# A change to a kernel

A Trainium2 kernel in Tile for eight cores. Each change is traced through the code before it is run; then its result is given, and at the end why.

## The inputs

From the reference program:

~~~python
kernel_name = 'mk_metaformer_d1_conv_nhwc256_r4_6ef7ac'
~~~

The reference program's inputs, by name, type and shape, before any split over the cores:

~~~text
x: bfloat16 [4, 48, 48, 64]
L0_conv_W_qkv: bfloat16 [64, 192]
L0_conv_b_qkv: bfloat16 [192]
L0_conv_W_proj: bfloat16 [64, 64]
L0_conv_b_proj: bfloat16 [64]
L0_ffn_router_w: bfloat16 [8, 64]
L0_ffn_w1: bfloat16 [8, 682, 64]
L0_ffn_w2: bfloat16 [8, 64, 682]
L0_ffn_w3: bfloat16 [8, 682, 64]
~~~

## The kernel

This version passes the check below.

~~~python
import numpy as np
import ml_dtypes
import concourse.bass as bass
from concourse import mybir
F32 = mybir.dt.float32
BF = mybir.dt.bfloat16
F16 = mybir.dt.float16
U16 = mybir.dt.uint16
U32 = mybir.dt.uint32
ALU = mybir.AluOpType
ACT = mybir.ActivationFunctionType
AX = mybir.AxisListType
CAP = 168
HT = 114
NE = 8
CH = (2, 0, 1)
SCALE = 8 ** -0.5
def input_shard_spec():
    return {"x": (("core_a", "core_b"), None, None, None)}
def _consts():
    p = np.arange(128)
    inv = 1.0 / 10000.0 ** (np.arange(2) / 2.0)
    n = np.arange(64)
    d = p % 8
    pos = np.where(d[:, None] < 4, (n // 8)[None, :], (n % 8)[None, :])
    ang = pos * inv[d % 2][:, None]
    f = np.zeros((128, 0), np.float32)
    cols = {}
    def add(store, name, a):
        cols[name] = (store["w"], a.shape[1])
        store["a"].append(a)
        store["w"] += a.shape[1]
    fs = {"a": [], "w": 0}
    add(fs, "cos", np.cos(ang).astype(np.float32))
    add(fs, "sin", np.sin(ang).astype(np.float32))
    h = (p % 64) // 8
    add(fs, "hmask", (h[:, None] == np.arange(8)[None, :]).astype(np.float32))
    add(fs, "eoff", np.tile(CAP * np.arange(1, 9, dtype=np.float32)[None, :], (128, 1)))
    add(fs, "io8", np.tile(1.0 * np.arange(8, dtype=np.float32)[None, :], (128, 1)))
    add(fs, "qmask", (p[:, None] // 16 == np.arange(8)[None, :]).astype(np.float32))
    add(fs, "mhalf", np.full((128, 4), -0.5, np.float32))
    add(fs, "identf", np.eye(128, dtype=np.float32)[:, 0:9])
    bs = {"a": [], "w": 0}
    add(bs, "ident", np.eye(128))
    add(bs, "tri", 1.0 * (p[:, None] < p[None, :]))
    add(bs, "eofb", np.tile(CAP * np.arange(8)[None, :], (128, 1)))
    reg = np.where(n // 8 < 4, 0, np.where(n // 8 < 6, 1, 2))
    oh = (np.arange(3)[:, None] == reg[None, :]) * 1.0
    r1 = np.zeros((8, 128))
    r1[:3] = np.tile(oh, (1, 2))
    r2 = np.zeros((8, 512))
    r2[:3] = np.tile(-1e30 * (1 - oh), (1, 8))
    ss = {"a": [], "w": 0}
    add(ss, "noh", -np.kron(np.eye(8), np.ones((1, 64))))
    add(ss, "reg1", r1)
    add(ss, "reg2", r2)
    sa = np.concatenate(ss["a"], 1).astype(ml_dtypes.bfloat16)
    fa = np.concatenate(fs["a"], 1).astype(np.float32)
    ba = np.concatenate(bs["a"], 1).astype(ml_dtypes.bfloat16)
    io = (p[:, None] % 16 == p[None, :] % 16).astype(np.float16)
    return fa, ba, sa, io, cols
def kernel(tc, ins, outs):
    nc = tc.nc
    out = outs[0]
    fa, ba, sa, io, cols = _consts()
    sa_d = nc.inline_tensor(sa, "const_small")
    fa_d = nc.inline_tensor(fa, "const_f32")
    ba_d = nc.inline_tensor(ba, "const_bf16")
    io_d = nc.inline_tensor(io, "const_f16")
    import contextlib
    with contextlib.ExitStack() as es:
        cst = es.enter_context(tc.sbuf_pool(name="cst", bufs=1))
        wk = es.enter_context(tc.sbuf_pool(name="wk", bufs=1))
        ps = es.enter_context(tc.psum_pool(name="ps", bufs=1))
        V, A, G, T = nc.vector, nc.scalar, nc.gpsimd, nc.tensor
        SL = NE * CAP
        x = ins["x"]
        pid = nc.sync.partition_id()
        hh = pid % 2
        xf = x[0].rearrange("h w c -> (h w) c").rearrange("(t a p) c -> a p t c", a=2, p=128)
        xa = cst.tile([128, 9, 64], BF, name="xa")
        nc.sync.dma_start(out=xa[:, 6:9, :], in_=xf[bass.ds(hh, 1), :, 6:9, :].squeeze(0))
        nc.sync.dma_start(out=xa[:, 0:6, :], in_=xf[bass.ds(hh, 1), :, 0:6, :].squeeze(0))
        ba_s = cst.tile([128, ba.shape[1]], BF, name="ba_s")
        A.dma_start(out=ba_s[:], in_=ba_d[:, :])
        fa_s = cst.tile([128, fa.shape[1]], F32, name="fa_s")
        A.dma_start(out=fa_s[:], in_=fa_d[:, :])
        sa_s = cst.tile([128, sa.shape[1]], BF, name="sa_s")
        V.memset(sa_s[:], 0.0)
        A.dma_start(out=sa_s[0:8, :], in_=sa_d[:, :])
        ones = cst.tile([128, 384], BF, name="ones")
        V.memset(ones[:], 1.0)
        mxa = cst.tile([128, 3, 128], BF, name="mxa")
        V.memset(mxa[:], 0.0)
        def cf(name):
            o, w = cols[name]
            return fa_s[:, o:o + w]
        def cb(name):
            o, w = cols[name]
            return ba_s[:, o:o + w]
        def cs(name, r):
            o, w = cols[name]
            return sa_s[0:r, o:o + w]
        wqkv = cst.tile([65, 192], BF, name="wqkv")
        G.dma_start(out=wqkv[0:64, :], in_=ins["L0_conv_W_qkv"][:, :])
        G.dma_start(out=wqkv[64:65, :], in_=ins["L0_conv_b_qkv"][:].unsqueeze(0))
        wp = cst.tile([65, 64], BF, name="wp")
        G.dma_start(out=wp[0:64, :], in_=ins["L0_conv_W_proj"][:, :])
        G.dma_start(out=wp[64:65, :], in_=ins["L0_conv_b_proj"][:].unsqueeze(0))
        rw = cst.tile([8, 64], BF, name="rw")
        G.dma_start(out=rw[:], in_=ins["L0_ffn_router_w"][:, :])
        io_s = cst.tile([128, 128], F16, name="io_s")
        G.dma_start(out=io_s[:], in_=io_d[:, :])
        xr2 = x[0].rearrange("(r a) w c -> a r (w c)", a=2)
        xres = cst.tile([128, 3, 3, 64], BF, name="xres")
        for i in CH:
            r0 = 8 * i + 2
            segs = [(0, 8, r0)] if i < 2 else [(0, 6, r0), (6, 8, 0)]
            for (a, b, r) in segs:
                nc.sync.dma_start(
                    out=xres[16 * a:16 * b, i].rearrange("p s c -> p (s c)"),
                    in_=xr2[bass.ds(hh, 1), r:r + b - a, :].squeeze(0).rearrange("r (k d) -> r k d", k=16))
        wT, wtail = [], []
        WO = 16
        for t_, nm in enumerate(("L0_ffn_w1", "L0_ffn_w3")):
            t = cst.tile([128, 1, WO + 2736], BF, name=f"T{nm}")
            u = cst.tile([128, 1, 16], BF, name=f"U{nm}")
            flat = ins[nm][:, :, :].rearrange("e h c -> (e h c)")
            wf = flat[0:2728 * 128].rearrange("(r k) -> r k", k=128) if t_ == 0 else flat[64:64 + 2727 * 128].rearrange("(r k) -> r k", k=128)
            last = 2728 - t_
            V.memset(t[:, 0, WO + 2727:], 0.0)
            nc.sync.dma_start_transpose(out=t[:, :, WO:WO + 2720], in_=wf[0:2720, :])
            nc.sync.dma_start_transpose(out=u[:], in_=wf[last - 16:last, :])
            wT.append(t)
            wtail.append(u)
        fl3 = ins["L0_ffn_w3"][:, :, :].rearrange("e h c -> (e h c)")
        edge = cst.tile([128, 1], BF, name="edge")
        G.dma_start(out=edge[64:128, :], in_=fl3[0:64].unsqueeze(1))
        G.dma_start(out=edge[0:64, :], in_=fl3[5455 * 64:5456 * 64].unsqueeze(1))
        w2n = cst.tile([128, 4, 684], BF, name="w2n")
        V.memset(w2n[:, :, 682:684], 0.0)
        nc.sync.dma_start(out=w2n[:, :, 0:682], in_=ins["L0_ffn_w2"][:, :, :].rearrange("e c h -> (e c) h").rearrange("(g p) h -> p g h", p=128))
        w2T = cst.tile([HT, 6, NE, 2, 64], BF, name="w2T")
        zz = cst.tile([96, SL // 96 * 128], BF, name="zz")
        xd, xg = [], []
        for c in range(3):
            t = tc.dram_tile([SL, 128], BF, name=f"xd{c}")
            xd.append(t)
            xg.append(cst.tile([128, 1, SL], BF, name=f"xg{c}"))
        def zero_xd():
            with tc.issue_after(rs_i[-1].ins):
                G.memset(zz[:], 0.0)
            for t in xd:
                nc.sync.dma_start(out=t[:, :].rearrange("(p a) c -> p (a c)", p=96), in_=zz[:])
        def prep_w(g):
            for hf in range(2):
                tp = ps.tile([HT, 3, 128], BF, name="w2tp", tag="m0")
                for k in range(3):
                    o = 2 * HT * k + hf
                    T.transpose(tp[:, k, :], w2n[:, g, o:o + 2 * HT - 1:2], cb("ident"))
                A.copy(w2T[:, 3 * hf:3 * hf + 3, 2 * g:2 * g + 2, 0], tp[:].rearrange("p q (e c) -> p q e c", e=2))
                V.tensor_copy(w2T[:, 3 * hf:3 * hf + 3, 2 * g:2 * g + 2, 1], w2T[:, 3 * hf:3 * hf + 3, 2 * g:2 * g + 2, 0])
        wr = cst.tile([65, 128], BF, name="wr")
        wv4 = wqkv[:, 0:128].rearrange("p (a b c) -> p a b c", b=2, c=2)
        wr4 = wr[:, :].rearrange("p (a b c) -> p a b c", b=2, c=2)
        V.tensor_scalar(wr4[:, :, 0, :], wv4[:, :, 1, :], -1.0, None, ALU.mult)
        V.tensor_copy(wr4[:, :, 1, :], wv4[:, :, 0, :])
        rwx = cst.tile([9, 64], F32, name="rwx")
        rsum = cst.tile([8, 1], F32, name="rsum")
        rwT = cst.tile([64, 9], F32, name="rwT")
        rhi = cst.tile([65, 9], BF, name="rhi")
        rlo = cst.tile([65, 9], BF, name="rlo")
        wpT = cst.tile([64, 65], F32, name="wpT")
        m2f = cst.tile([65, 9], F32, name="m2f")
        mhi = cst.tile([65, 9], BF, name="mhi")
        mlo = cst.tile([65, 9], BF, name="mlo")
        def prep_router():
            V.memset(rwx[:], -1.0 / 64.0)
            V.tensor_reduce(rsum[:], rw[:], AX.X, ALU.add)
            V.tensor_scalar(rsum[:], rsum[:], -1.0 / 64.0, None, ALU.mult)
            V.tensor_scalar(rwx[0:8, :], rw[:], rsum[:], None, ALU.add)
            rt_ps = ps.tile([64, 9], F32, name="rt_ps", tag="w0")
            T.transpose(rt_ps[:], rwx[:], cf("identf")[0:9, 0:9])
            V.tensor_copy(rwT[:], rt_ps[:])
            V.tensor_copy(rhi[0:64], rwT[:])
            V.tensor_tensor(rlo[0:64], rwT[:], rhi[0:64], ALU.subtract)
            V.memset(rhi[64:65], 0.0)
            V.memset(rlo[64:65], 0.0)
            wpt_ps = ps.tile([64, 66], BF, name="wpt_ps", tag="w0")
            T.transpose(wpt_ps[:, 0:65], wp[:], cb("ident")[0:65, 0:65])
            V.tensor_copy(wpT[:], wpt_ps[:, 0:65])
            m2_ps = ps.tile([65, 9], F32, name="m2_ps", tag="w0")
            T.matmul(m2_ps[:], lhsT=wpT[:], rhs=rwT[:], start=True, stop=True)
            V.tensor_copy(m2f[:], m2_ps[:])
            V.tensor_copy(mhi[:], m2f[:])
            V.tensor_tensor(mlo[:], m2f[:], mhi[:], ALU.subtract)
        xnT, V2, QKbd, atw = [], [], [], []
        for c in range(3):
            t = cst.tile([65, 384], BF, name=f"xnT{c}")
            A.copy(t[64:65, :], ones[64:65, :])
            xnT.append(t)
            t = cst.tile([128, 3, 128], BF, name=f"QKbd{c}")
            V.memset(t[0:64, :, 64:128], 0.0)
            V.memset(t[64:128, :, 0:64], 0.0)
            QKbd.append(t)
        for c in range(3):
            t = cst.tile([128, 3, 2, 4, 2, 9], BF, name=f"V2{c}")
            V.memset(t[:], 0.0)
            V.memset(t[0:64, :, :, :, 0, 8:9], 1.0)
            V.memset(t[64:128, :, :, :, 1, 8:9], 1.0)
            V2.append(t)
            t = cst.tile([65, 384], BF, name=f"atw{c}")
            A.copy(t[64:65, :], ones[64:65, :])
            atw.append(t)
        xrTs = []
        for c in range(3):
            t = cst.tile([65, 384], BF, name=f"xrT{c}")
            A.activation(t[64:65, :], ones[64:65, :], ACT.Copy, scale=0.0)
            xrTs.append(t)
        yT = cst.tile([128, 3, NE, CAP], BF, name="yT")
        x2a = cst.tile([128, 3, 3, 64], F32, name="x2a")
        gat = cst.tile([128, 3, 2, 3], F32, name="gat")
        grw = cst.tile([128, 3, 2, 3], F32, name="grw")
        Ma = cst.tile([128, 3, 3, 8], BF, name="Ma")
        oha = cst.tile([128, 3, 2, 3, 8], F32, name="oha")
        xnda = cst.tile([128, 3, 3, 2, 64], BF, name="xnda")
        wid = cst.tile([128, 3, 24], U16, name="wid")
        mhalf = cf("mhalf")
        last_exp = []
        mt_i = []
        pe_last = []
        rs_i = []
        cnt = [0]
        def rsqrt(ci, dst, ssq, eps):
            v = wk.tile([128, 3], F32, name=f"rsv{ci}")
            V.tensor_scalar(v[:], ssq, 1.0 / 64.0, eps, ALU.mult, ALU.add)
            with tc.high_priority():
                rs_i.append(G.tensor_tensor(dst, v[:], mhalf[:, 0:3], ALU.pow))
        def chunk(ci):
            i = CH[ci]
            nt = lambda shape, dt, name: wk.tile(shape, dt, name=f"{name}{ci}")
            pt = lambda shape, dt, name, tag: ps.tile(shape, dt, name=name, tag=f"{tag}{ci}")
            xt = xa[:, 3 * i:3 * i + 3, :]
            s = nt([128, 3], F32, "ln_s")
            V.tensor_reduce(s[:], xt, AX.X, ALU.add)
            xc = nt([128, 3, 64], F32, "ln_xc")
            V.scalar_tensor_tensor(xc[:], s[:].unsqueeze(2).to_broadcast([128, 3, 64]), -1.0 / 64.0, xt, ALU.mult, ALU.add)
            sq = nt([128, 3, 64], F32, "ln_sq")
            V.tensor_tensor(sq[:], xc[:], xc[:], ALU.mult)
            ssq = nt([128, 3], F32, "ln_ssq")
            V.tensor_reduce(ssq[:], sq[:], AX.X, ALU.add)
            rs = nt([128, 3], F32, "ln_rs")
            rsqrt(ci, rs[:], ssq[:], 1e-6)
            xn = nt([128, 3, 64], BF, "xn")
            V.tensor_tensor(xn[:], xc[:], rs[:].unsqueeze(2).to_broadcast([128, 3, 64]), ALU.mult)
            yield
            tp = pt([64, 384], BF, "tp", "m")
            for j in range(3):
                T.transpose(tp[:, 128 * j:128 * j + 128], xn[:, j, :], cb("ident"))
            XT = xnT[ci]
            A.copy(XT[0:64, :], tp[:])
            XT3 = XT[:].rearrange("p (j t) -> p j t", j=3)
            t1 = nt([128, 6, 64], BF, "rope1")
            t2 = nt([128, 6, 64], BF, "rope2")
            rot = nt([128, 6, 64], BF, "rot")
            for (w, dst, tab, tg) in ((wqkv, t1, "cos", "m"), (wr, t2, "sin", "m")):
                qk = pt([128, 2, 192], F32, "qk", tg)
                for a in range(2):
                    for g in range(2):
                        T.matmul(qk[64 * g:64 * g + 64, a, :], lhsT=w[:, 64 * a:64 * a + 64],
                                 rhs=XT3[:, :, 64 * g:64 * g + 64], start=True, stop=True)
                V.tensor_tensor(dst[:], qk[:].rearrange("p a (j n) -> p (a j) n", j=3), cf(tab).unsqueeze(1).to_broadcast([128, 6, 64]), ALU.mult)
            V.tensor_tensor(rot[:], t1[:], t2[:], ALU.add)
            yield
            bd = QKbd[ci]
            for g in range(2):
                G.tensor_copy(bd[64 * g:64 * g + 64, :, 64 * g:64 * g + 64], rot[64 * g:64 * g + 64, 0:3])
            ex = nt([128, 3, 8, 64], BF, "qkex")
            hm = cf("hmask")
            for h in (7, 0, 1, 2, 6, 3, 4, 5):
                if h >= 6:
                    A.activation(ex[:, :, h, :], rot[:, 3:6], ACT.Copy, scale=hm[:, h:h + 1])
                else:
                    V.tensor_scalar(ex[:, :, h, :], rot[:, 3:6], hm[:, h:h + 1], None, ALU.mult)
            vp = pt([128, 3, 2, 4, 8], F32, "vp", "m")
            wv = wqkv[:, 128:192].rearrange("p (a b d) -> p b a d", b=2, d=8)
            for j in range(3):
                for a in range(2):
                    for b in range(2):
                        T.matmul(vp[64 * b:64 * b + 64, j, a], lhsT=XT3[:, j, 64 * a:64 * a + 64], rhs=wv[:, b], start=True, stop=True)
            v2 = V2[ci]
            for b in range(2):
                A.copy(v2[64 * b:64 * b + 64, :, :, :, b, 0:8].rearrange("p j a h d -> p (j a) h d"), vp[64 * b:64 * b + 64].rearrange("p j a h d -> p (j a) h d"))
            xrp = pt([64, 384], BF, "xrp", "m")
            for q in range(3):
                T.transpose(xrp[:, 128 * q:128 * q + 128], xres[:, i, q, :], cb("ident"))
            xrT = xrTs[ci]
            A.copy(xrT[0:64, :], xrp[:])
            yield
            pv = pt([128, 3, 4, 2, 2, 9], F32, "pv", "m")
            at = nt([128, 3, 4, 2, 8], BF, "at")
            msk = (i == 2)
            for j in range(3):
                S = ps.tile([128, 512], F32, name="S", tag=("s0", "w0", "s1", "s2")[(3 * ci + j) % 4])
                cnt[0] += 1
                T.matmul(S[:], lhsT=bd[:, j, :], rhs=ex[:, j].rearrange("p h n -> p (h n)"), start=True, stop=not msk)
                if msk:
                    T.matmul(S[:], lhsT=cs("reg1", 128), rhs=cs("reg2", 128), start=False, stop=True)
                mx = mxa[:, ci]
                V.tensor_reduce(mx[:, 0:8], S[:].rearrange("p (h n) -> p h n", h=8), AX.X, ALU.max)
                mt = ps.tile([128, 128], BF, name="mt", tag="w1")
                T.transpose(mt[:], mx, cb("ident"))
                mT = nt([128, 128], BF, "mT")
                mt_i.append(V.tensor_copy(mT[:], mt[:]))
                T.matmul(S[:], lhsT=mT[:], rhs=cs("noh", 128), start=False, stop=True, skip_group_check=True)
                Pr = nt([128, 512], BF, f"Pr{j}_")
                last_exp.append(A.activation(Pr[:], S[:], ACT.Exp, scale=SCALE))
                PT = nt([128, 4, 128], BF, f"PT{j}_")
                nc.sync.dma_start_transpose(out=PT[:], in_=Pr[:])
                yield
                for h in range(4):
                    T.matmul(pv[:, j, h].rearrange("p a b d -> p a (b d)"), lhsT=PT[:, h, :], rhs=v2[:, j, :, h].rearrange("p a b d -> p a (b d)"), start=True, stop=True)
            rec = nt([128, 12, 2, 2], F32, "rec")
            pv5 = pv[:].rearrange("p j h a b d -> p (j h) a b d")
            V.reciprocal(rec[:], pv5[:, :, :, :, 8])
            for a in range(2):
                V.tensor_tensor(at[64 * a:64 * a + 64].rearrange("p j h b d -> p (j h) b d"), pv5[64 * a:64 * a + 64, :, a, :, 0:8],
                                rec[64 * a:64 * a + 64, :, a].unsqueeze(3).to_broadcast([64, 12, 2, 8]), ALU.mult)
            atp = pt([64, 3, 2, 64], BF, "atp", "m")
            for j in range(3):
                atp_i = T.transpose(atp[:, j].rearrange("p g n -> p (g n)"), at[:, j].rearrange("p h b d -> p (h b d)"), cb("ident"))
            pe_last.append(atp_i)
            AW = atw[ci][0:64, :].rearrange("p (s w) -> p s w", s=8)
            for j in range(3):
                src = atp[:, j].rearrange("p g (s u) -> p g s u", s=8)
                for (u0, u1) in ([(0, 8)] if j < 2 else [(0, 6), (6, 8)]):
                    w0 = (16 * j + 4 + 2 * u0) % 48
                    dst = AW[:, :, w0:w0 + 2 * (u1 - u0)].rearrange("p s (u g) -> p g s u", g=2)
                    A.copy(dst, src[:, :, :, u0:u1])
            yield
            A3 = atw[ci][:].rearrange("p (t s) -> p t s", s=3)
            raw = pt([128, 3, 9], F32, "raw", "m")
            for q in range(3):
                xs = xrT[:, 128 * q:128 * q + 128]
                T.matmul(raw[:, q, :], lhsT=xs, rhs=rhi[:], start=True, stop=False)
                T.matmul(raw[:, q, :], lhsT=xs, rhs=rlo[:], start=False, stop=False)
                T.matmul(raw[:, q, :], lhsT=A3[:, :, q], rhs=mhi[:], start=False, stop=False)
                T.matmul(raw[:, q, :], lhsT=A3[:, :, q], rhs=mlo[:], start=False, stop=True)
            raws = nt([128, 3, 9], F32, "raws")
            V.tensor_copy(raws[:], raw[:])
            pr = pt([128, 3, 64], F32, "pr", "m")
            for q in range(3):
                T.matmul(pr[:, q, :], lhsT=A3[:, :, q], rhs=wp[:], start=True, stop=True)
            x2 = x2a[:, ci]
            V.tensor_tensor(x2, pr[:], xres[:, i], ALU.add)
            sq = nt([128, 3, 64], F32, "ln_sq")
            ssq = nt([128, 3], F32, "ln_ssq")
            for q in range(3):
                A.activation(sq[:, q], x2[:, q], ACT.Square, bias=raws[:, q, 8:9], accum_out=ssq[:, q:q + 1])
            rs = nt([128, 3], F32, "ln_rs")
            rsqrt(ci, rs[:], ssq[:], 1e-5)
            xc = nt([128, 3, 64], F32, "ln_xc")
            V.tensor_tensor(xc[:], x2, raws[:, :, 8:9].to_broadcast([128, 3, 64]), ALU.add)
            yield
            B8 = [128, 3, 8]
            t8 = nt([128, 3, 8], F32, "t8")
            e8 = nt([128, 3, 8], U32, "e8")
            for q in range(3):
                V.max(t8[:, q, :], raws[:, q, 0:8])
            for q in range(3):
                V.max_index(e8[:, q, :], t8[:, q, :], raws[:, q, 0:8])
            oh = oha[:, ci]
            V.tensor_tensor(oh, e8[:, :, 0:2].rearrange("p q k -> p k q").unsqueeze(3).to_broadcast([128, 2, 3, 8]),
                            cf("io8").unsqueeze(1).unsqueeze(1).to_broadcast([128, 2, 3, 8]), ALU.is_equal)
            M = Ma[:, ci]
            V.tensor_tensor(M, oh[:, 0], oh[:, 1], ALU.add)
            rk = pt([128, 3, 8], F32, "rk", "m")
            for q in range(3):
                T.matmul(rk[:, q, :], lhsT=ones[0:1, 0:128], rhs=cb("eofb")[0:1, :], start=True, stop=False)
                T.matmul(rk[:, q, :], lhsT=cb("tri"), rhs=M[:, q, :], start=False, stop=(q == 0))
                for qp in range(q):
                    T.matmul(rk[:, q, :], lhsT=ones[:, 0:128], rhs=M[:, qp, :], start=False, stop=(qp == q - 1))
            xnd = xnda[:, ci]
            V.tensor_tensor(xnd[:, :, 0, :], xc[:], rs[:].unsqueeze(2).to_broadcast([128, 3, 64]), ALU.mult)
            A.copy(xnd[:, :, 1, :], xnd[:, :, 0, :])
            B28 = [128, 2, 3, 8]
            rks = nt([128, 3, 8], F32, "rks")
            inv = nt([128, 3, 8], F32, "inv")
            V.tensor_tensor(inv[:], rk[:], cf("eoff").unsqueeze(1).to_broadcast(B8), ALU.is_ge)
            V.scalar_tensor_tensor(rks[:], inv[:], 65536.0, rk[:], ALU.mult, ALU.add)
            tt = nt(B28, F32, "tt")
            idr = nt([128, 2, 3], F32, "idr")
            V.tensor_tensor(tt[:], oh, rks[:].unsqueeze(1).to_broadcast(B28), ALU.mult)
            V.tensor_reduce(idr[:], tt[:], AX.X, ALU.add)
            iu = nt([128, 2, 3], U32, "iu")
            V.tensor_copy(iu[:], idr[:])
            yield
            scs = []
            nfree = (4, 3, 6)[ci]
            for q in range(3):
                for k in range(2):
                  with tc.issue_after(rs_i[4 + ci].ins) if len(scs) >= nfree else contextlib.nullcontext():
                    sc = G.indirect_dma_start(xd[ci][:, :], bass.IndirectOffsetOnAxis(ap=iu[:, k, q:q + 1], axis=0),
                                              xnd[:, q].rearrange("p a c -> p (a c)"), None, oob_is_err=False)
                    for o in scs:
                        tc.declare_no_dep(sc.ins, o.ins, reason="disjoint rows")
                    scs.append(sc)
            xt_i = nc.sync.dma_start_transpose(out=xg[ci][:], in_=xd[ci][:, :])
            for o in scs:
                tc.add_manual_dep(xt_i.ins, o.ins.name, mybir.DependencyInfo(mybir.DependencyClass.Sync, mybir.DependencyReason.DATA), reason="gather after all scatters")
            yield
            d9 = nt([128, 3, 9], F32, "d9")
            V.tensor_tensor(d9[:, :, 0:8], raws[:, :, 0:8], t8[:, :, 0:1].to_broadcast(B8), ALU.subtract)
            V.tensor_tensor(d9[:, :, 8], t8[:, :, 1], t8[:, :, 0], ALU.subtract)
            V.tensor_tensor(d9[:], d9[:], rs[:].unsqueeze(2).to_broadcast([128, 3, 9]), ALU.mult)
            th = nt([128, 3, 9], F32, "th")
            A.activation(th[:], d9[:], ACT.Tanh, scale=0.5)
            z = nt([128, 3, 9], F32, "z")
            V.tensor_scalar(z[:], th[:], -1.0, 1.0, ALU.mult, ALU.add)
            V.reciprocal(z[:], z[:])
            V.scalar_tensor_tensor(z[:], th[:], 1.0, z[:], ALU.add, ALU.mult)
            Z = nt([128, 3], F32, "Z")
            V.tensor_reduce(Z[:], z[:, :, 0:8], AX.X, ALU.add)
            den = nt([128, 3], F32, "den")
            V.scalar_tensor_tensor(den[:], Z[:], 1e-9, z[:, :, 8], ALU.mult, ALU.add)
            V.tensor_scalar(den[:], den[:], 1.0, None, ALU.add)
            gt = grw[:, ci]
            V.reciprocal(gt[:, 0, :], den[:])
            V.tensor_tensor(gt[:, 1, :], gt[:, 0, :], z[:, :, 8], ALU.mult)
            val = nt([128, 2, 3], F32, "val")
            V.tensor_scalar(val[:], idr[:], 60000.0, None, ALU.is_lt)
            V.tensor_tensor(gat[:, ci], gt, val[:], ALU.mult)
            idx = nt([128, 2, 3], F32, "idx")
            V.tensor_scalar(idx[:], idr[:], float(SL - 1), None, ALU.min)
            D = nt([128, 6, 8], F16, "D")
            V.tensor_tensor(D[:], idx[:].rearrange("p k s -> p (k s)").unsqueeze(2).to_broadcast([128, 6, 8]), cf("qmask").unsqueeze(1).to_broadcast([128, 6, 8]), ALU.mult)
            for k in range(2):
                wps = pt([128, 24], F32, "wps", "m")
                T.matmul(wps[:], lhsT=io_s[:], rhs=D[:, 3 * k:3 * k + 3, :].rearrange("p a b -> p (a b)"), start=True, stop=True)
                V.tensor_copy(wid[64 * k:64 * k + 64, ci, :], wps[64 * k:64 * k + 64, :])
            yield
        def tails():
            for t_, (u, t) in enumerate(zip(wtail, wT)):
                with tc.issue_after(last_exp[0].ins):
                    A.copy(t[:, 0, WO + 2720:WO + 2728 - t_], u[:, 0, 8 + t_:16])
            with tc.issue_after(last_exp[0].ins):
                A.copy(wT[1][64:128, 0, WO - 1:WO], edge[64:128, :])
            with tc.issue_after(last_exp[0].ins):
                A.copy(wT[1][0:64, 0, WO + 2727:WO + 2728], edge[0:64, :])
        HB = [("w0", "w1"), ("s0", "s1"), ("m1", "m2")]
        yps = {}
        def ffn_h(c, e, hf):
            hb = HB[(2 * (NE * c + e) + hf) % 3]
            h1 = ps.tile([HT, 3, CAP], F32, name="h1", tag=hb[0])
            h3 = ps.tile([HT, 3, CAP], F32, name="h3", tag=hb[1])
            for m in range(3):
                r = WO + 341 * e + HT * m
                for (hp, w, p) in ((h1, wT[0], hf), (h3, wT[1], 1 - hf)):
                    lo = 64 * p
                    rr = r - (1 if (hp is h3 and hf == 0) else 0)
                    T.matmul(hp[:, m, :], lhsT=w[lo:lo + 64, 0, rr:rr + HT], rhs=xg[c][lo:lo + 64, 0, e * CAP:(e + 1) * CAP], start=True, stop=True)
            hs_t = wk.tile([HT, 3, CAP], BF, name="hsil", bufs=4)
            hh_t = wk.tile([HT, 3, CAP], BF, name="hprod", bufs=4)
            with tc.issue_after(last_exp[-1].ins):
                A.activation(hs_t[:], h1[:], ACT.Silu)
            V.tensor_tensor(hh_t[:], hs_t[:], h3[:], ALU.mult)
            return hh_t
        def ytag():
            cnt[0] += 1
            return ("m0", "s2")[cnt[0] % 2]
        def ffn_y(c, e, hf, ht):
            if e % 3 == 0 and hf == 0:
                yps[c] = ps.tile([128, 3, CAP], F32, name="yp", tag=ytag())
            yp = yps[c]
            for m in range(3):
                T.matmul(yp[:, e % 3, :], lhsT=w2T[:, 3 * hf + m, e].rearrange("p d c -> p (d c)"),
                         rhs=ht[:, m, :], start=(hf == 0 and m == 0), stop=(hf == 1 and m == 2))
            if hf == 1 and (e % 3 == 2 or e == NE - 1):
                eb = e - e % 3
                A.copy(yT[:, c, eb:e + 1, :], yp[:, 0:e + 1 - eb, :])
        obs = []
        def combine(ci):
            g = wk.tile([128, 384], BF, name="yg", bufs=2)
            G.indirect_copy(g[:], yT[:, ci].rearrange("p e c -> p (e c)"), wid[:, ci, :], True)
            pab = ps.tile([128, 3, 2, 64], F32, name="pab", tag=ytag())
            o1 = wk.tile([128, 3, 64], F32, name="o1", bufs=2)
            ob = cst.tile([128, 3, 64], BF, name=f"ob{ci}")
            for q in range(3):
                T.matmul(pab[:, q].rearrange("p k c -> p (k c)"), lhsT=g[:, 128 * q:128 * q + 128], rhs=cb("ident"), start=True, stop=True)
            for q in range(3):
                V.scalar_tensor_tensor(o1[:, q, :], pab[:, q, 0], gat[:, ci, 0, q:q + 1], x2a[:, ci, q, :], ALU.mult, ALU.add)
            for q in range(3):
                V.scalar_tensor_tensor(ob[:, q, :], pab[:, q, 1], gat[:, ci, 1, q:q + 1], o1[:, q, :], ALU.mult, ALU.add)
            obs.append(ob)
        def spill_flag():
            ct = ps.tile([1, 24], F32, name="ct", tag=ytag())
            for q in range(3):
                T.matmul(ct[:].rearrange("p (c e) -> p c e", c=3), lhsT=ones[:, 0:1], rhs=Ma[:, :, q, :], start=(q == 0), stop=(q == 2))
            cm = cst.tile([1, 1], F32, name="cm")
            V.tensor_reduce(cm[:], ct[:], AX.X, ALU.max)
            ci_ = cst.tile([1, 1], mybir.dt.int32, name="cmi")
            V.tensor_copy(ci_[:], cm[:])
            return ci_
        def spill_fix():
            sx = cst.tile([128, 384], BF, name="sx")
            go = cst.tile([128, 2, 3, 8], F32, name="sgo")
            dg = cst.tile([128, 2, 3], F32, name="sdg")
            with tc.For_i(0, 3) as ci:
                xnd = xnda[:, bass.ds(ci, 1)].squeeze(1)
                sp = ps.tile([128, 384], BF, name="spx", tag="w0")
                for q in range(3):
                    T.transpose(sp[:, 128 * q:128 * q + 128], xnd[:, q].rearrange("p a c -> p (a c)"), cb("ident"))
                A.copy(sx[:], sp[:])
                V.tensor_tensor(dg[:], grw[:, bass.ds(ci, 1)].squeeze(1), gat[:, bass.ds(ci, 1)].squeeze(1), ALU.subtract)
                V.tensor_tensor(go[:], oha[:, bass.ds(ci, 1)].squeeze(1), dg[:].unsqueeze(3).to_broadcast([128, 2, 3, 8]), ALU.mult)
                V.tensor_tensor(go[:, 0], go[:, 0], go[:, 1], ALU.add)
                with tc.For_i(0, NE) as e:
                    hp = []
                    wst = wk.tile([128, 2, 342], BF, name="wst")
                    for t, w in enumerate(wT):
                        V.tensor_copy(wst[0:64, t], w[0:64, 0, bass.ds(WO + 341 * e, 342)])
                        V.tensor_copy(wst[64:128, t], w[64:128, 0, bass.ds(WO - t + 341 * e, 342)])
                    w2st = wk.tile([HT, 6, 64], BF, name="w2st")
                    V.tensor_copy(w2st[:], w2T[:, :, bass.ds(e, 1), 0, :].squeeze(2))
                    for m in range(6):
                        r = HT * (m % 3)
                        pr2 = []
                        for t, w in enumerate(wT):
                            lo = 64 * ((m // 3) ^ t)
                            h = ps.tile([HT, 384], F32, name=f"sh{t}", tag=HB[m % 3][t])
                            T.matmul(h[:], lhsT=wst[lo:lo + 64, t, r:r + HT], rhs=sx[lo:lo + 64, :], start=True, stop=True)
                            pr2.append(h)
                        u = wk.tile([HT, 384], BF, name="shs", bufs=2)
                        A.activation(u[:], pr2[0][:], ACT.Silu)
                        v = wk.tile([HT, 384], BF, name="shp", bufs=6)
                        V.tensor_tensor(v[:], u[:], pr2[1][:], ALU.mult)
                        hp.append(v)
                    y = ps.tile([128, 3, 64], F32, name="sy", tag="m0")
                    for q in range(3):
                        for m in range(6):
                            T.matmul(y[:, q], lhsT=hp[m][:, 128 * q:128 * q + 128], rhs=w2st[:, m], start=(m == 0), stop=(m == 5))
                    x2 = x2a[:, bass.ds(ci, 1)].squeeze(1)
                    t3 = wk.tile([128, 3, 64], F32, name="st3")
                    V.tensor_tensor(t3[:], y[:], go[:, 0, :, bass.ds(e, 1)].to_broadcast([128, 3, 64]), ALU.mult)
                    V.tensor_tensor(x2, x2, t3[:], ALU.add)
        gens = [chunk(ci) for ci in range(3)]
        def run(ci, n):
            for _ in range(n):
                next(gens[ci], None)
        run(0, 1)
        run(1, 1)
        run(2, 1)
        zero_xd()
        run(0, 5)
        run(1, 5)
        with tc.issue_after(mt_i[4].ins):
            prep_router()
        run(2, 5)
        run(0, 3)
        run(1, 2)
        run(0, 1)
        run(1, 1)
        tails()
        for g in range(4):
            prep_w(g)
        run(2, 2)
        run(1, 1)
        run(2, 2)
        seq = [(c, e) for c in range(3) for e in range(NE)]
        halves = [(c, e, hf) for (c, e) in seq for hf in range(2)]
        done = {}
        nh = 0
        warm = ps.tile([128, 512], F32, name="warm", tag="s2")
        for _ in range(60):
            with tc.issue_after(pe_last[2].ins):
                T.matmul(warm[:, 0:128], lhsT=ones[:, 0:128], rhs=cb("ident"), start=True, stop=True)
        N = len(halves)
        def ffn(n0, n1):
            with tc.manual_schedule(engines={mybir.EngineType.PE}):
                for n in range(n0, n1):
                    if n < N:
                        done[n] = ffn_h(*halves[n])
                    for m in ([n - 4, n - 3] if n >= 4 and n % 2 == 0 else []):
                        c, e, hf = halves[m]
                        ffn_y(c, e, hf, done[m])
                        if c > 0 and e == 2 and hf == 1:
                            combine(c - 1)
        KIF = 2 * NE + 3
        ffn(0, 6)
        cmi = spill_flag()
        over = nc.values_load(cmi[0:1, 0:1], min_val=0, max_val=384)
        run(0, 1)
        run(1, 1)
        run(2, 1)
        ffn(6, KIF)
        with tc.If(over > CAP):
            spill_fix()
        ffn(KIF, N + 4)
        with tc.manual_schedule(engines={mybir.EngineType.PE}):
            combine(2)
        every = [cst.tile([128, 8, 192], BF, name=f"ev{c}") for c in range(3)]
        with tc.collective(replica_groups=[list(range(8))], shared_outs=[e[:] for e in every], sems=3) as cc:
            for c in range(3):
                cc.remote_dma_broadcast_einops(every[c][:], obs[c][:].rearrange("p s c -> p (s c)"), remote_sem=cc.sems[c], repeat="R p f -> S p R f")
            for c in range(3):
                cc.wait_inc(cc.sems[c], 16, acquire=[every[c][:]])
        q = 0
        for c in range(3):
            i = CH[c]
            for r in range(8):
                b, h_ = r // 2, r % 2
                segs = [(0, 8)] if i < 2 else [(0, 6), (6, 8)]
                for (a0, a1) in segs:
                    h0 = (16 * i + 4 + h_ + 2 * a0) % 48
                    dst = out[b, h0:h0 + 2 * (a1 - a0) - 1:2, :, :].rearrange("h w c -> h (w c)").rearrange("h (k d) -> h k d", k=16)
                    eng = nc.sync if c < 2 else (nc.scalar, nc.gpsimd)[q % 2]
                    q += 1 if c == 2 else 0
                    st = eng.dma_start(out=dst, in_=every[c][16 * a0:16 * a1, r, :])
                    if c < 2:
                        prev = st
                    else:
                        tc.add_manual_dep(st.ins, prev.ins.name, mybir.DependencyInfo(mybir.DependencyClass.Sync, mybir.DependencyReason.DATA), reason="stores in order")
~~~

## The check

Each version is built for the chip and then run in the instruction-level simulator with its race detector on. The run must end, and the outputs must be finite and agree with the reference within bounds. A version can fail by a data race, a semaphore race, a deadlock, NaN or inf, wrong values, a read of memory that it has not written, or a refusal by the build. The simulator fills memory that was never written with NaN and refuses most reads of bytes that still belong to an earlier tile. Tile gives a tile its slot at its first write; tiles of one tag take their slots in the order in which the code first writes them, while other ready work may be reordered; a deadlock over slots is found when the kernel is built.

## Change 1, to the kernel above

~~~diff
--- before.py
+++ after.py
@@ -11,6 +11,9 @@
 ACT = mybir.ActivationFunctionType
 AX = mybir.AxisListType
 CAP = 168
+SORTED = (164, 140, 132, 124, 116, 112, 104, 100)
+CAPS = ((CAP,) * 8, SORTED, SORTED)
+OFFS = tuple(tuple(sum(c[:e]) for e in range(9)) for c in CAPS)
 HT = 114
 NE = 8
 CH = (2, 0, 1)
@@ -35,7 +38,10 @@
     add(fs, "sin", np.sin(ang).astype(np.float32))
     h = (p % 64) // 8
     add(fs, "hmask", (h[:, None] == np.arange(8)[None, :]).astype(np.float32))
-    add(fs, "eoff", np.tile(CAP * np.arange(1, 9, dtype=np.float32)[None, :], (128, 1)))
+    for c in range(2):
+        add(fs, f"eoff{c}", np.tile(np.array(OFFS[c][1:], np.float32)[None, :], (128, 1)))
+    add(fs, "tie", np.tile(np.arange(8, dtype=np.float32)[None, :] / 16, (128, 1)))
+    add(fs, "capt", np.tile(np.array(CAPS, np.float32).reshape(1, 24), (128, 1)))
     add(fs, "io8", np.tile(1.0 * np.arange(8, dtype=np.float32)[None, :], (128, 1)))
     add(fs, "qmask", (p[:, None] // 16 == np.arange(8)[None, :]).astype(np.float32))
     add(fs, "mhalf", np.full((128, 4), -0.5, np.float32))
@@ -43,7 +49,8 @@
     bs = {"a": [], "w": 0}
     add(bs, "ident", np.eye(128))
     add(bs, "tri", 1.0 * (p[:, None] < p[None, :]))
-    add(bs, "eofb", np.tile(CAP * np.arange(8)[None, :], (128, 1)))
+    for c in range(2):
+        add(bs, f"eofb{c}", np.tile(1.0 * np.array(OFFS[c][:8])[None, :], (128, 1)))
     reg = np.where(n // 8 < 4, 0, np.where(n // 8 < 6, 1, 2))
     oh = (np.arange(3)[:, None] == reg[None, :]) * 1.0
     r1 = np.zeros((8, 128))
@@ -73,7 +80,7 @@
         wk = es.enter_context(tc.sbuf_pool(name="wk", bufs=1))
         ps = es.enter_context(tc.psum_pool(name="ps", bufs=1))
         V, A, G, T = nc.vector, nc.scalar, nc.gpsimd, nc.tensor
-        SL = NE * CAP
+        SLS = [o[8] for o in OFFS]
         x = ins["x"]
         pid = nc.sync.partition_id()
         hh = pid % 2
@@ -122,8 +129,11 @@
                     in_=xr2[bass.ds(hh, 1), r:r + b - a, :].squeeze(0).rearrange("r (k d) -> r k d", k=16))
         wT, wtail = [], []
         WO = 16
+        wTT = cst.tile([128, 2, WO + 2736], BF, name="wTT")
+        wS = [None] + [cst.tile([128, 2, NE, 343], BF, name=f"wS{c}") for c in (1, 2)]
+        perm = [None] + [cst.tile([1, 8], mybir.dt.int32, name=f"perm{c}") for c in (1, 2)]
         for t_, nm in enumerate(("L0_ffn_w1", "L0_ffn_w3")):
-            t = cst.tile([128, 1, WO + 2736], BF, name=f"T{nm}")
+            t = wTT[:, t_:t_ + 1, :]
             u = cst.tile([128, 1, 16], BF, name=f"U{nm}")
             flat = ins[nm][:, :, :].rearrange("e h c -> (e h c)")
             wf = flat[0:2728 * 128].rearrange("(r k) -> r k", k=128) if t_ == 0 else flat[64:64 + 2727 * 128].rearrange("(r k) -> r k", k=128)
@@ -141,17 +151,18 @@
         V.memset(w2n[:, :, 682:684], 0.0)
         nc.sync.dma_start(out=w2n[:, :, 0:682], in_=ins["L0_ffn_w2"][:, :, :].rearrange("e c h -> (e c) h").rearrange("(g p) h -> p g h", p=128))
         w2T = cst.tile([HT, 6, NE, 2, 64], BF, name="w2T")
-        zz = cst.tile([96, SL // 96 * 128], BF, name="zz")
+        zz = cst.tile([128, 12 * 128], BF, name="zz")
         xd, xg = [], []
         for c in range(3):
-            t = tc.dram_tile([SL, 128], BF, name=f"xd{c}")
+            t = tc.dram_tile([SLS[c], 128], BF, name=f"xd{c}")
             xd.append(t)
-            xg.append(cst.tile([128, 1, SL], BF, name=f"xg{c}"))
+            xg.append(cst.tile([128, 1, SLS[c]], BF, name=f"xg{c}"))
         def zero_xd():
             with tc.issue_after(rs_i[-1].ins):
                 G.memset(zz[:], 0.0)
-            for t in xd:
-                nc.sync.dma_start(out=t[:, :].rearrange("(p a) c -> p (a c)", p=96), in_=zz[:])
+            for t, n in zip(xd, SLS):
+                a = next(a for a in range(1, 13) if n % a == 0 and n // a <= 128)
+                nc.sync.dma_start(out=t[:, :].rearrange("(p a) c -> p (a c)", a=a), in_=zz[0:n // a, 0:a * 128])
         def prep_w(g):
             for hf in range(2):
                 tp = ps.tile([HT, 3, 128], BF, name="w2tp", tag="m0")
@@ -217,7 +228,7 @@
             t = cst.tile([65, 384], BF, name=f"xrT{c}")
             A.activation(t[64:65, :], ones[64:65, :], ACT.Copy, scale=0.0)
             xrTs.append(t)
-        yT = cst.tile([128, 3, NE, CAP], BF, name="yT")
+        yT = [cst.tile([128, SLS[c]], BF, name=f"yT{c}") for c in range(3)]
         x2a = cst.tile([128, 3, 3, 64], F32, name="x2a")
         gat = cst.tile([128, 3, 2, 3], F32, name="gat")
         grw = cst.tile([128, 3, 2, 3], F32, name="grw")
@@ -373,20 +384,38 @@
             V.tensor_tensor(oh, e8[:, :, 0:2].rearrange("p q k -> p k q").unsqueeze(3).to_broadcast([128, 2, 3, 8]),
                             cf("io8").unsqueeze(1).unsqueeze(1).to_broadcast([128, 2, 3, 8]), ALU.is_equal)
             M = Ma[:, ci]
+            B28 = [128, 2, 3, 8]
+            if ci > 0:
+                Me = nt([128, 3, 8], BF, "Me")
+                V.tensor_tensor(Me[:], oh[:, 0], oh[:, 1], ALU.add)
+                ce = pt([128, 8], F32, "ce", "m")
+                for q in range(3):
+                    T.matmul(ce[:], lhsT=ones[:, 0:128], rhs=Me[:, q, :], start=(q == 0), stop=(q == 2))
+                ca = nt([128, 8], F32, "ca")
+                V.tensor_tensor(ca[:], ce[:], cf("tie"), ALU.subtract)
+                gr = nt([128, 8, 8], F32, "gr")
+                V.tensor_tensor(gr[:], ca[:].unsqueeze(1).to_broadcast([128, 8, 8]), ca[:].unsqueeze(2).to_broadcast([128, 8, 8]), ALU.is_gt)
+                er = nt([128, 8], F32, "er")
+                V.tensor_reduce(er[:], gr[:], AX.X, ALU.add)
+                orr = nt(B28, F32, "orr")
+                rsel = nt([128, 2, 3], F32, "rsel")
+                V.tensor_tensor(orr[:], oh, er[:].unsqueeze(1).unsqueeze(1).to_broadcast(B28), ALU.mult)
+                V.tensor_reduce(rsel[:], orr[:], AX.X, ALU.add)
+                V.tensor_tensor(orr[:], rsel[:].unsqueeze(3).to_broadcast(B28), cf("io8").unsqueeze(1).unsqueeze(1).to_broadcast(B28), ALU.is_equal)
+                oh = orr[:]
             V.tensor_tensor(M, oh[:, 0], oh[:, 1], ALU.add)
             rk = pt([128, 3, 8], F32, "rk", "m")
             for q in range(3):
-                T.matmul(rk[:, q, :], lhsT=ones[0:1, 0:128], rhs=cb("eofb")[0:1, :], start=True, stop=False)
+                T.matmul(rk[:, q, :], lhsT=ones[0:1, 0:128], rhs=cb(f"eofb{min(ci, 1)}")[0:1, :], start=True, stop=False)
                 T.matmul(rk[:, q, :], lhsT=cb("tri"), rhs=M[:, q, :], start=False, stop=(q == 0))
                 for qp in range(q):
                     T.matmul(rk[:, q, :], lhsT=ones[:, 0:128], rhs=M[:, qp, :], start=False, stop=(qp == q - 1))
             xnd = xnda[:, ci]
             V.tensor_tensor(xnd[:, :, 0, :], xc[:], rs[:].unsqueeze(2).to_broadcast([128, 3, 64]), ALU.mult)
             A.copy(xnd[:, :, 1, :], xnd[:, :, 0, :])
-            B28 = [128, 2, 3, 8]
             rks = nt([128, 3, 8], F32, "rks")
             inv = nt([128, 3, 8], F32, "inv")
-            V.tensor_tensor(inv[:], rk[:], cf("eoff").unsqueeze(1).to_broadcast(B8), ALU.is_ge)
+            V.tensor_tensor(inv[:], rk[:], cf(f"eoff{min(ci, 1)}").unsqueeze(1).to_broadcast(B8), ALU.is_ge)
             V.scalar_tensor_tensor(rks[:], inv[:], 65536.0, rk[:], ALU.mult, ALU.add)
             tt = nt(B28, F32, "tt")
             idr = nt([128, 2, 3], F32, "idr")
@@ -394,6 +423,13 @@
             V.tensor_reduce(idr[:], tt[:], AX.X, ALU.add)
             iu = nt([128, 2, 3], U32, "iu")
             V.tensor_copy(iu[:], idr[:])
+            if ci > 0:
+                pq = nt([1, 8, 8], F32, "pq")
+                V.tensor_tensor(pq[:], er[0:1].unsqueeze(1).to_broadcast([1, 8, 8]), cf("io8")[0:1].unsqueeze(2).to_broadcast([1, 8, 8]), ALU.is_equal)
+                V.tensor_tensor(pq[:], pq[:], cf("io8")[0:1].unsqueeze(1).to_broadcast([1, 8, 8]), ALU.mult)
+                pf = nt([1, 8], F32, "pf")
+                V.tensor_reduce(pf[:], pq[:], AX.X, ALU.add)
+                V.tensor_copy(perm[ci][:], pf[:])
             yield
             scs = []
             nfree = (4, 3, 6)[ci]
@@ -431,7 +467,7 @@
             V.tensor_scalar(val[:], idr[:], 60000.0, None, ALU.is_lt)
             V.tensor_tensor(gat[:, ci], gt, val[:], ALU.mult)
             idx = nt([128, 2, 3], F32, "idx")
-            V.tensor_scalar(idx[:], idr[:], float(SL - 1), None, ALU.min)
+            V.tensor_scalar(idx[:], idr[:], float(SLS[ci] - 1), None, ALU.min)
             D = nt([128, 6, 8], F16, "D")
             V.tensor_tensor(D[:], idx[:].rearrange("p k s -> p (k s)").unsqueeze(2).to_broadcast([128, 6, 8]), cf("qmask").unsqueeze(1).to_broadcast([128, 6, 8]), ALU.mult)
             for k in range(2):
@@ -447,41 +483,58 @@
                 A.copy(wT[1][64:128, 0, WO - 1:WO], edge[64:128, :])
             with tc.issue_after(last_exp[0].ins):
                 A.copy(wT[1][0:64, 0, WO + 2727:WO + 2728], edge[0:64, :])
+        def perm_load(c, eng):
+            return nc.values_load_multi_w_load_instructions(perm[c][0:1, :], engines=[eng], min_val=0, max_val=7,
+                                                            skip_runtime_bounds_check_because="the table is a permutation of 0..7 by construction")[1]
+        def stage(c):
+            rs_ = perm_load(c, mybir.EngineType.SP)
+            for r in range(NE):
+                nc.sync.dma_start(out=wS[c][:, :, r, :], in_=wTT[:, :, bass.ds(rs_[r] * 341 + (WO - 1), 343)])
         HB = [("w0", "w1"), ("s0", "s1"), ("m1", "m2")]
         yps = {}
         def ffn_h(c, e, hf):
             hb = HB[(2 * (NE * c + e) + hf) % 3]
-            h1 = ps.tile([HT, 3, CAP], F32, name="h1", tag=hb[0])
-            h3 = ps.tile([HT, 3, CAP], F32, name="h3", tag=hb[1])
+            cp, o = CAPS[c][e], OFFS[c][e]
+            h1 = ps.tile([HT, 3, cp], F32, name="h1", tag=hb[0])
+            h3 = ps.tile([HT, 3, cp], F32, name="h3", tag=hb[1])
             for m in range(3):
-                r = WO + 341 * e + HT * m
-                for (hp, w, p) in ((h1, wT[0], hf), (h3, wT[1], 1 - hf)):
+                r = (WO + 341 * e if c == 0 else 1) + HT * m
+                for (hp, t, p) in ((h1, 0, hf), (h3, 1, 1 - hf)):
                     lo = 64 * p
                     rr = r - (1 if (hp is h3 and hf == 0) else 0)
-                    T.matmul(hp[:, m, :], lhsT=w[lo:lo + 64, 0, rr:rr + HT], rhs=xg[c][lo:lo + 64, 0, e * CAP:(e + 1) * CAP], start=True, stop=True)
-            hs_t = wk.tile([HT, 3, CAP], BF, name="hsil", bufs=4)
-            hh_t = wk.tile([HT, 3, CAP], BF, name="hprod", bufs=4)
+                    w = wTT[lo:lo + 64, t, rr:rr + HT] if c == 0 else wS[c][lo:lo + 64, t, e, rr:rr + HT]
+                    T.matmul(hp[:, m, :], lhsT=w, rhs=xg[c][lo:lo + 64, 0, o:o + cp], start=True, stop=True)
+            hs_f = wk.tile([HT, 3 * CAP], BF, name="hsil", bufs=4)
+            hh_f = wk.tile([HT, 3 * CAP], BF, name="hprod", bufs=4)
+            hs_t = hs_f[:, 0:3 * cp].rearrange("p (m c) -> p m c", m=3)
+            hh_t = hh_f[:, 0:3 * cp].rearrange("p (m c) -> p m c", m=3)
             with tc.issue_after(last_exp[-1].ins):
-                A.activation(hs_t[:], h1[:], ACT.Silu)
-            V.tensor_tensor(hh_t[:], hs_t[:], h3[:], ALU.mult)
+                A.activation(hs_t, h1[:], ACT.Silu)
+            V.tensor_tensor(hh_t, hs_t, h3[:], ALU.mult)
             return hh_t
         def ytag():
             cnt[0] += 1
             return ("m0", "s2")[cnt[0] % 2]
+        pregs = {}
         def ffn_y(c, e, hf, ht):
+            eb = e - e % 3
+            o, b, cp = OFFS[c][e], OFFS[c][eb], CAPS[c][e]
             if e % 3 == 0 and hf == 0:
-                yps[c] = ps.tile([128, 3, CAP], F32, name="yp", tag=ytag())
+                w = OFFS[c][min(eb + 3, NE)] - b
+                yps[c] = ps.tile([128, w], F32, name="yp", tag=ytag())
             yp = yps[c]
+            if c > 0 and c not in pregs:
+                pregs[c] = perm_load(c, mybir.EngineType.PE)
             for m in range(3):
-                T.matmul(yp[:, e % 3, :], lhsT=w2T[:, 3 * hf + m, e].rearrange("p d c -> p (d c)"),
+                w = w2T[:, 3 * hf + m, e] if c == 0 else w2T[:, 3 * hf + m, bass.ds(pregs[c][e], 1)].squeeze(1)
+                T.matmul(yp[:, o - b:o - b + cp], lhsT=w.rearrange("p d c -> p (d c)"),
                          rhs=ht[:, m, :], start=(hf == 0 and m == 0), stop=(hf == 1 and m == 2))
             if hf == 1 and (e % 3 == 2 or e == NE - 1):
-                eb = e - e % 3
-                A.copy(yT[:, c, eb:e + 1, :], yp[:, 0:e + 1 - eb, :])
+                A.copy(yT[c][:, b:o + cp], yp[:])
         obs = []
         def combine(ci):
             g = wk.tile([128, 384], BF, name="yg", bufs=2)
-            G.indirect_copy(g[:], yT[:, ci].rearrange("p e c -> p (e c)"), wid[:, ci, :], True)
+            G.indirect_copy(g[:], yT[ci][:], wid[:, ci, :], True)
             pab = ps.tile([128, 3, 2, 64], F32, name="pab", tag=ytag())
             o1 = wk.tile([128, 3, 64], F32, name="o1", bufs=2)
             ob = cst.tile([128, 3, 64], BF, name=f"ob{ci}")
@@ -497,7 +550,10 @@
             for q in range(3):
                 T.matmul(ct[:].rearrange("p (c e) -> p c e", c=3), lhsT=ones[:, 0:1], rhs=Ma[:, :, q, :], start=(q == 0), stop=(q == 2))
             cm = cst.tile([1, 1], F32, name="cm")
-            V.tensor_reduce(cm[:], ct[:], AX.X, ALU.max)
+            cx = cst.tile([1, 24], F32, name="cx")
+            V.tensor_tensor(cx[:], ct[:], cf("capt")[0:1], ALU.subtract)
+            V.tensor_reduce(cm[:], cx[:], AX.X, ALU.max)
+            V.tensor_scalar(cm[:], cm[:], 0.0, None, ALU.max)
             ci_ = cst.tile([1, 1], mybir.dt.int32, name="cmi")
             V.tensor_copy(ci_[:], cm[:])
             return ci_
@@ -563,9 +619,11 @@
         tails()
         for g in range(4):
             prep_w(g)
+        stage(1)
         run(2, 2)
         run(1, 1)
         run(2, 2)
+        stage(2)
         seq = [(c, e) for c in range(3) for e in range(NE)]
         halves = [(c, e, hf) for (c, e) in seq for hf in range(2)]
         done = {}
@@ -593,7 +651,7 @@
         run(1, 1)
         run(2, 1)
         ffn(6, KIF)
-        with tc.If(over > CAP):
+        with tc.If(over > 0):
             spill_fix()
         ffn(KIF, N + 4)
         with tc.manual_schedule(engines={mybir.EngineType.PE}):
~~~

### Trace

1. The hunks in order.
 - Constants: `CAPS`, `OFFS`, `eoff0/1`, `tie`, `capt`, `eofb0/1`; `SL` becomes `SLS`.
 - `wTT` replaces the two `T…` tiles; `wS[1..2]` ([128,2,8,343]) and `perm[1..2]` are new.
 - `zz` becomes [128,1536]; `xd`, `xg` and `yT` are sized per chunk.
 - `chunk`: for ci>0 the experts are ranked by count; `ce` is a new PSUM tile on tag m1/m2; `oh` is rebound to rank space; `perm` is written.
 - `perm_load` and `stage` are new: SP DMAs from `wTT` to `wS` at register offsets.
 - `ffn_h` and `ffn_y` use per-rank capacities, `wS`, and PE registers for `w2T`.
 - `spill_flag` subtracts the capacities, and the test becomes `over > 0`.

2. Constants. The `SORTED` offsets are 0, 164, 304, 436, 560, 676, 788, 892, 992. Does bf16 hold them in `eofb1`? 304 and 436 are even; 560, 676, 788 and 892 are multiples of 4, so 8 significant bits suffice. For c=0 the largest is 1176 = 8·147, exact as well. `min(ci, 1)` selects table 1 for both sorted chunks, which have equal caps.

3. `zero_xd`. For n=1344 the first a with n%a==0 and n/a≤128 is 12 (112 partitions); for n=992 it is 8 (124 partitions). `zz[0:n // a, 0:a * 128]` is inside [128,1536] and fully memset. The transposing load of 992 rows is 62·16 rows, which meets the Trainium skill's DMA page on a multiple of 16.

4. Ranking. `gr[p,i,j] = ca[j] > ca[i]`, reduced over j, gives `er[i]`, the number of experts ahead of i. Counts are integers and `tie` is e/16 < 1/2, so all `ca` differ and `er` is a permutation. `ce` has ones as lhsT over 128 columns, so every partition holds the same counts. `ce` is read by one VectorE op with an SBUF second input; the one-PSUM-input limit holds. `pq[r,e] = (er[e]==r)·e` sums to the expert at rank r. `perm` is int32 and its values are in 0..7.

5. Is `oha` damaged for the spill path? `oh = orr[:]` rebinds the Python name only; `oha[:, ci]` keeps expert indices, which `spill_fix` needs. `Ma` is in rank space and `capt` follows rank order, so `spill_flag` compares matching columns. The clamp at 0 keeps `over` within 0..384.

6. Slots on tag m1/m2: `raw`, `pr`, `ce`, `rk` follow one another, and each is consumed before the next needs its slot: `ce` is read by `ca`, which depends on nothing later. No cycle appears.

7. Is `perm` written before it is loaded? Chunk 1 has run 1+5+2+1 = 9 segments before `stage(1)`; the ninth ends at the `yield` after `V.tensor_copy(perm[ci][:], pf[:])`. Chunk 2 has run 1+5+2+2 = 10 before `stage(2)`. `tails()` precedes both stages, so the tail and edge columns are traced earlier as well.

8. `ffn_y` for c=1 first runs at m=16, i.e. n=20, which is past KIF=19, so the PE register load falls after the `If`. The slice `w2T[:, 3*hf+m, ds].squeeze(1)` is [HT,2,64], flattening to 128 columns. `yp` widths: 504 for c=0 groups 0 and 1, 336 for its last, and 436, 352, 204 for the sorted chunks; all fit 512 fp32. Only one expert is open at a time in the bank, because hf=0 and hf=1 are issued together.

9. `stage`: `in_=wTT[:, :, bass.ds(rs_[r] * 341 + (WO - 1), 343)]`. Bounds: rank value 7 gives 2387+15 = 2402 up to 2745, below 2752. Value 3 gives 1038..1381. Value 0 gives columns 15..357, for all 128 partitions and both t. Who writes column 15?
 - The transposes write `t[:, :, WO:WO + 2720]`, from column 16.
 - The memset writes `t[:, 0, WO + 2727:]`, from column 2743.
 - `tails` writes 2736..2743, and the edge copy writes `wT[1][64:128, 0, WO - 1:WO]`, which is column 15 for t=1 and partitions 64–127 only.
 So column 15 is unwritten for t=0 on all 128 partitions and for t=1 on partitions 0–63. No other line writes columns 0–15.

10. Can this read be avoided by the data? `perm` is a permutation of 0..7, so exactly one of the eight DMAs of each stage has value 0. The unwritten bytes are read on every input, twice.

11. Does anything consume them later? In `ffn_h`, `r = 1 + HT*m`. For t=0, rr starts at 1. For t=1, hf=0, the partitions are 64–127 and rr starts at 0, which holds the written edge. For t=1, hf=1, the partitions are 0–63 and rr starts at 1. The copied garbage at local column 0 never enters a matmul, so the values would come out right; the DMA read itself remains. The previous access in `spill_fix` splits halves, `w[0:64, 0, bass.ds(WO + 341 * e, 342)]` and `w[64:128, 0, bass.ds(WO - t + 341 * e, 342)]`, and so touches written columns only.

12. Upper end: the last column read for value 7 is 2744 = WO+2728, covered by the memset; m=2 reads local columns to 342 and the extra hidden unit meets the zeros of `w2n[:, :, 682:684]`. Closed.

13. SBUF growth is 2·10976 = 21952 bytes per partition for `wS`, less savings in `xg`, `yT` and `zz`; the large tiles add to well under 208 KiB.

14. Weighing. Ranking, offsets, spill and PSUM use hold. The one fault found is the never-written column 15 of `wTT` read by the stage DMA of expert 0, certain on every schedule. The check names a read of unwritten memory as a failure; the doubt is whether a DMA that merely moves such bytes is refused, or reported as NaN on the way. The forecast is a read of unwritten memory at `stage(1)`.

Verdict before the run: it reads memory that it has not written, or goes out of bounds (chance of passing: 17 in 100).

### Result

The version read memory that it had not written, or went out of bounds.

~~~text
concourse.bass_interp.WorkerFailure: Worker process crashed during simulation: 1 (exit code 1), 2 (exit code 1), 3 (exit code 1), 4 (exit code 1), 5 (exit code 1), 6 (exit code 1), 7 (exit code 1), 8 (exit code 1)
Worker 1 raised RuntimeError: Attempt to read data for sbuf tensor wTT_134 (id: 17) accessed memory that's partially uninitialized
(The other workers' errors are in this exception's `raised`, and on stderr.)
~~~

## Trying a fix

Step 9 found it: the tensor in `wTT_134 (id: 17)` is `wTT`, and the stage DMA for expert 0 reads column 15, unwritten except for t=1 on partitions 64–127. The repair writes that column before the edge copy; one memset of the leading pad serves both stages.

~~~diff
--- before.py
+++ after.py
@@ -131,4 +131,5 @@
         WO = 16
         wTT = cst.tile([128, 2, WO + 2736], BF, name="wTT")
+        V.memset(wTT[:, :, 0:WO], 0.0)
         wS = [None] + [cst.tile([128, 2, NE, 343], BF, name=f"wS{c}") for c in (1, 2)]
         perm = [None] + [cst.tile([1, 8], mybir.dt.int32, name=f"perm{c}") for c in (1, 2)]
~~~

Columns 0–15 now hold zeros on every partition and for both t, so values 0 to 7 of `perm` all read written columns. Tile orders the later edge copy after the memset, which keeps the edge value. No space or slot is added. The remaining risk is a fault hidden behind the crash, in the register-indexed PE reads, the ranked slots or the output values; a pass is more likely than not. Chance of passing: 77 in 100.

The patched version passed the check.

The run shows that nothing else stopped this version and that its outputs stay within the bounds; that the edge value survives follows from the order of the memset and the edge copy. The patch only quiets the check: the zeros land in local column 0 of `wS`, which `ffn_h` reads only for t=1 on partitions 64–127, where the edge stands. Columns 0–14 are zeroed without need. Splitting the copy in `stage` by half and by t, so that only t=1 on partitions 64–127 starts at `WO - 1`, was another place; a split by half alone would still read column 15 unwritten for t=0 on partitions 64–127. The patched version was not run on a chip.

## Why change 1 failed

The deciding rule comes from the check's description and the simulator's message: a `dma_start`'s read of SBUF memory that was never written fails, even if the DMA only moves such bytes.

In the passing kernel column 15 was just as unwritten, but `ffn_h` and `spill_fix` touched it only on partitions 64–127 of the `w3` tile, where the edge stands. By the code a chip would carry unused bytes, so only the checker objects; not run on a chip.

The trace in hindsight. The forecast was right. Step 9 decided it, by listing every writer of column 15; steps 10 and 11 hold as well. One number is wrong if it is counted as step 9's own "15..357" is: "Value 3 gives 1038..1381" should end at 1380 (1038 + 343 − 1); nothing rests on it. Step 14's doubt, "whether a DMA that merely moves such bytes is refused", is settled: the simulator refuses the read. Step 13 formed no total; the patched version passed, so space was not an obstacle, and the ranking, offsets and register loads met no failure on the inputs run.

To carry over. When a change replaces split per-half reads by one wide copy that starts a column early, list the writers of that extra column for every partition and half, even if no matmul uses it.
